# A change to a kernel

A Trainium2 kernel in Tile for eight cores. Each change is traced through the code before it is run; then its result is given, and at the end why.

## The inputs

From the reference program:

~~~python
kernel_name = 'mk_seq_preln_d1_jaxref_r4_f66671'
~~~

The reference program's inputs, by name, type and shape, before any split over the cores:

~~~text
L0_attn_x: bfloat16 [2, 2048, 256]
L0_attn_Wq: bfloat16 [256, 256]
L0_attn_bq: bfloat16 [256]
L0_attn_Wk: bfloat16 [256, 256]
L0_attn_bk: bfloat16 [256]
L0_attn_Wv: bfloat16 [256, 256]
L0_attn_bv: bfloat16 [256]
L0_attn_Wo: bfloat16 [256, 256]
L0_attn_bo: bfloat16 [256]
L0_ffn_w_gate: bfloat16 [704, 256]
L0_ffn_w_up: bfloat16 [704, 256]
L0_ffn_w_down: bfloat16 [256, 704]
~~~

## The kernel

This version passes the check below.

~~~python
import math
import numpy as np
import ml_dtypes
import concourse.bass as bass
import concourse.tile as tile
from concourse import mybir
from concourse.libnrt import get_dma_mask_from_physical, logical_to_physical_core_id
BF = mybir.dt.bfloat16
F32 = mybir.dt.float32
I32 = mybir.dt.int32
I16 = mybir.dt.int16
OP = mybir.AluOpType
AF = mybir.ActivationFunctionType
AX = mybir.AxisListType
POOL = mybir.EngineType.Pool
T = 2048
D = 256
NB = 4
GROUP8 = [list(range(8))]
NoSync = mybir.DependencyInfo(mybir.DependencyClass.NoSync, mybir.DependencyReason.DATA)
def input_shard_spec():
    return {
        "L0_attn_x": ("core_a", None, None),
        "L0_attn_Wq": (("core_b", "hbm"), None),
        "L0_attn_Wk": (("core_b", "hbm"), None),
        "L0_attn_Wv": (("core_b", "hbm"), None),
        "L0_attn_bq": (("core_b", "hbm"),),
        "L0_attn_bk": (("core_b", "hbm"),),
        "L0_ffn_w_gate": (("core_a", "core_b", "hbm"), None),
        "L0_ffn_w_up": (("core_a", "core_b", "hbm"), None),
        "L0_ffn_w_down": (("core_a", "core_b", "hbm"), None),
    }
def _consts():
    bf = ml_dtypes.bfloat16
    ident = np.eye(128, dtype=np.float32)
    perm = np.zeros((128, 128), np.float32)
    fold = np.zeros((128, 128), np.float32)
    for h in range(4):
        for r in range(16):
            perm[h * 16 + r, 32 * h + r] = 1.0
            if r < 8:
                perm[h * 16 + r + 8, 32 * h + 16 + r] = -1.0
            else:
                perm[h * 16 + r - 8, 32 * h + 16 + r] = 1.0
            fold[32 * h + r, 32 * h + r] = 1.0
            fold[32 * h + 16 + r, 32 * h + r] = 1.0
    aug = np.zeros((128, 128), np.float32)
    hsel = np.zeros((128, 128), np.float32)
    for h in range(4):
        aug[32 * h : 32 * h + 32, 32 * h + 16] = -1.125
        hsel[16 * h : 16 * h + 16, 32 * h : 32 * h + 32] = 1.0 / 16
    kk, qq = np.meshgrid(np.arange(128), np.arange(128), indexing="ij")
    neg = np.where(kk > qq, -1e30, 0.0)
    tri = np.where(kk > qq, 0.0, 1.0)
    cb = np.concatenate([ident, perm, fold, aug, neg, tri, hsel], axis=1).astype(bf)
    pos = np.arange(1, T + 1, dtype=np.float64)
    theta = 2500.0 ** (-2.0 * np.arange(8) / 16)
    rope = np.zeros((128, T), np.float64)
    for h in range(4):
        for r in range(16):
            rope[32 * h + r] = np.cos(pos * theta[r % 8])
            rope[32 * h + 16 + r] = np.sin(pos * theta[r % 8])
    cf = np.zeros((128, 6), np.float32)
    cf[16::32, 0] = 1.0
    cf[:, 1] = -0.5
    for h in range(4):
        cf[32 * h : 32 * h + 32, 2 + h % 2] = 1.0
    cf[:, 4] = 1.0 - cf[:, 0]
    first = np.concatenate([cb, cf.view(np.uint16).view(bf), rope[:, 0:512].astype(bf)], axis=1)
    grow = np.ones((128, 2, 512))
    for w in range(2):
        grow[16::32, w, :] = np.minimum(np.sqrt(2 * np.log(pos[:512])) / 3.7, 1.0)
        grow[:, w, :] *= cf[:, 2 + w : 3 + w]
    return np.ascontiguousarray(first).view(np.float32), rope[:, 512:].astype(bf), grow.astype(bf)
class _Counted:
    def __init__(self, eng, kind):
        self._eng, self._kind, self.ns = eng, kind, 0.0
    def take(self):
        ns, self.ns = self.ns, 0.0
        return ns
    def __getattr__(self, name):
        fn = getattr(self._eng, name)
        def call(*args, **kw):
            o = kw.get("out", args[0] if args else None)
            src = kw.get("in_", kw.get("in0", kw.get("rhs", o)))
            n = src.free_size() if self._kind == "pe" else max(o.free_size(), src.free_size())
            if self._kind == "pe":
                self.ns += 0.52 * (128 if name == "transpose" else n) + 5
            else:
                psum = src.space == bass.MemoryType.PSUM
                rate = 1.05
                if name == "tensor_copy" and src.dtype == BF:
                    rate = 0.52
                elif name in ("tensor_scalar", "scalar_tensor_tensor") and psum:
                    rate = 1.16
                elif name in ("tensor_scalar", "tensor_single_scalar") and src.dtype != F32:
                    rate = 0.4
                elif name == "tensor_tensor" and src.dtype == BF and kw["in1"].dtype == BF:
                    rate = 0.52 if kw["in1"].ndim == 3 and kw["in1"].shape[1] != n // 16 else 0.8
                self.ns += 68 + rate * n
            return fn(*args, **kw)
        return call
DV = 0
AHEAD = 2000
class _Thread:
    def __init__(self, gen, ready=0.0):
        self.gen, self.ready = gen, ready
def kernel(tc, ins, outs):
    nc = tc.nc
    V = _Counted(nc.vector, "dve")
    PE = _Counted(nc.tensor, "pe")
    out = outs[0]
    x = ins["L0_attn_x"]
    cb_np, rope_np, grow_np = _consts()
    cb_d = nc.inline_tensor(cb_np, name="cb")
    rope_d = nc.inline_tensor(rope_np, name="rope")
    grow_d = nc.inline_tensor(grow_np, name="grow")
    pid = nc.sync.partition_id()
    tok0 = (pid & 3) * 128
    with (
        tc.sbuf_pool(name="const", bufs=1) as cp,
        tc.sbuf_pool(name="work", bufs=2) as wp,
        tc.sbuf_pool(name="pp", bufs=6) as pp,
        tc.psum_pool(name="psS", bufs=2) as psS,
        tc.psum_pool(name="psO", bufs=1) as psO,
        tc.psum_pool(name="psM", bufs=3) as psM,
    ):
        cb_t = cp.tile([128, 710], F32, name="cb_s")
        cb = cb_t[:].bitcast(BF)
        grow = cp.tile([128, 2, 512], BF, name="grow_s")
        rope_t = cp.tile([128, T - 512], BF, name="rope_s")
        xt = [cp.tile([128, 4, D], BF, name=f"xt{j}") for j in range(NB)]
        xres = cp.tile([128, NB, D], BF, name="xres")
        wnat = cp.tile([64, 3, D], BF, name="wnat")
        bvc = cp.tile([128, 2], BF, name="bvc")
        bo2 = cp.tile([128, D], F32, name="bo2")
        bcol = cp.tile([64, 2], BF, name="bcol")
        bo_r = cp.tile([128, D], BF, name="bo_r")
        xrb = cp.tile([128, NB, D], F32, name="xrb")
        wo_n = cp.tile([128, 2, 256], BF, name="wo_n")
        wt = cp.tile([128, 688], BF, name="wt")
        vx = [cp.tile([128, 4, 4, 32], BF, name=f"vx{j}") for j in range(NB)]
        qT = [[cp.tile([128, 512], BF, name=f"qT{j}{w}") for w in range(2)] for j in range(NB)]
        kT = [cp.tile([128, 512], BF, name=f"kT{j}") for j in range(NB)]
        yall = [cp.tile([128, D], BF, name=f"yall{j}") for j in range(NB)]
        oall = [cp.tile([128, 8, D], BF, name=f"oall{j}") for j in range(NB)]
        wall = cp.tile([128, 8, 608], BF, name="wall")
        piece = cp.tile([128, 608], BF, name="piece")
        rlok = cp.tile([128, NB, 2, 16], BF, name="rlok")
        ones = cp.tile([128, 16], BF, name="ones")
        fsend = cp.tile([16, 1], F32, name="fsend")
        frecv = cp.tile([16, 8], F32, name="frecv")
        ident = cb[:, 0:128]
        perm = cb[0:64, 128:256]
        fold = cb[:, 256:384]
        augpat = cb[:, 384:512]
        hsel = cb[0:64, 768:896]
        neg = cb[:, 512:640]
        tri = cb[:, 640:768]
        cf = cb_t[:, 448:454]
        kaug, nhalf, notaug = cf[:, 0:1], cf[:, 1:2], cf[:, 4:5]
        hmask = [cf[:, 2:3], cf[:, 3:4]]
        def rope(j):
            return cb[:, 908:1420] if j == 0 else rope_t[:, j * 512 - 512 : j * 512]
        def xblk(j):
            return x[0, j * 512 : (j + 1) * 512, :].rearrange("(t p) f -> p t f", p=128)
        warm = wp.tile([128, 1], F32, name="warm")
        nc.vector.memset(warm[:], 0.0)
        nc.gpsimd.memset(ones[:], 1.0)
        wz = cp.tile([128, 512], BF, name="wz")
        nc.vector.memset(wz[:], 0.0)
        nc.scalar.activation(out=warm[:], in_=warm[:], func=AF.Exp)
        nc.sync.dma_start(out=xt[0][:], in_=xblk(0))
        nc.sync.dma_start(out=cb_t[:], in_=cb_d[:])
        for i, n in enumerate(("q", "k")):
            nc.gpsimd.dma_start(
                out=bcol[:, i : i + 1], in_=ins[f"L0_attn_b{n}"][:].rearrange("(p o) -> p o", o=1)
            )
        for i, n in ((1, "k"), (0, "q"), (2, "v")):
            nc.sync.dma_start(out=wnat[:, i, :], in_=ins[f"L0_attn_W{n}"][:, :])
        nc.sync.dma_start(out=xt[1][:], in_=xblk(1))
        nc.sync.dma_start(out=grow[:], in_=grow_d[:])
        nc.gpsimd.dma_start(out=bvc[:], in_=ins["L0_attn_bv"][:].rearrange("(k p) -> p k", k=2))
        for j in range(NB):
            (nc.gpsimd if j else nc.vector).memset(vx[j][:], 1.0)
        nc.vector.memset(wt[64:128, 0:512], 0.0)
        nc.sync.dma_start(out=wt[0:88, 0:256], in_=ins["L0_ffn_w_gate"][:, :])
        nc.sync.dma_start(out=wt[0:88, 256:512], in_=ins["L0_ffn_w_up"][:, :])
        nc.sync.dma_start(
            out=wt[:, 512:688], in_=ins["L0_ffn_w_down"][:, :].rearrange("r (c k) -> (r c) k", c=4)
        )
        nc.sync.dma_start(out=rope_t[:], in_=rope_d[:])
        nc.sync.dma_start(out=xt[2][:], in_=xblk(2))
        nc.sync.dma_start(
            out=wo_n[:], in_=ins["L0_attn_Wo"][:, :].rearrange("(a p) f -> p a f", p=128)
        )
        nc.sync.dma_start(out=xt[3][:], in_=xblk(3))
        nc.sync.dma_start(
            out=bo_r[:], in_=ins["L0_attn_bo"][:].rearrange("(o p) -> o p", o=1).to_broadcast([128, D])
        )
        for j in range(NB):
            nc.sync.dma_start(out=xres[:, j, :], in_=x[0, bass.ds(tok0 + j * 512, 128), :])
        with tc.collective(
            replica_groups=GROUP8,
            shared_outs=[wall[:], frecv[:], *[t[:] for t in yall], *[t[:] for t in oall]],
            sems=2 + 2 * NB,
        ) as cc:
            wsem, ysem, osem = cc.sems[0], cc.sems[1 : 1 + NB], cc.sems[1 + NB : 1 + 2 * NB]
            fsem = cc.sems[1 + 2 * NB]
            obank = {}
            olist = {}
            pend = []
            def stats(src, n, tag):
                st = wp.tile([128, n, 6], F32, name=f"st{tag}")
                mv = wp.tile([128, n, 2], F32, name=f"mv{tag}")
                for t in range(n):
                    V.bn_stats(out=st[:, t, :], in_=src[:, t, :])
                for t in range(n):
                    V.bn_aggr(out=mv[:, t, :], in_=st[:, t, :])
                return mv
            def rstd(mv, n, tag):
                ve = wp.tile([128, n], F32, name=f"ve{tag}")
                nc.gpsimd.tensor_scalar(
                    out=ve[:], in0=mv[:, :, 1], scalar1=1e-5, scalar2=1.0, op0=OP.add, op1=OP.mult
                )
                rs = wp.tile([128, n], F32, name=f"rs{tag}")
                nc.gpsimd.tensor_tensor(out=rs[:], in0=ve[:], in1=nhalf.to_broadcast([128, n]), op=OP.pow)
                return rs
            def normed(src, mv, rs, n, xh):
                for t in range(n):
                    V.tensor_scalar(
                        out=xh[:, t, :], in0=src[:, t, :], scalar1=mv[:, t, 0:1], scalar2=rs[:, t : t + 1],
                        op0=OP.subtract, op1=OP.mult,
                    )
            wqk = cp.tile([128, 2, 2, 128], BF, name="wqk")
            wv = cp.tile([128, 2, 64], BF, name="wv")
            bext = cp.tile([128, 3], F32, name="bext")
            augm = cp.tile([128, 128], BF, name="augm")
            def proj_weights():
                p1 = psM.tile([128, 2, 2, 128], F32, name="m")
                for i in range(2):
                    for kt in range(2):
                        PE.matmul(
                            p1[:, i, kt, :], lhsT=wnat[:, i, kt * 128 : kt * 128 + 128], rhs=perm,
                            start=True, stop=True,
                        )
                nc.scalar.copy(out=wqk[:], in_=p1[:])
                p2 = psM.tile([128, 2, 64], F32, name="m")
                for kt in range(2):
                    PE.matmul(
                        p2[:, kt, :], lhsT=wnat[:, 2, kt * 128 : kt * 128 + 128],
                        rhs=ident[0:64, 0:64], start=True, stop=True,
                    )
                nc.scalar.copy(out=wv[:], in_=p2[:])
                l1 = wp.tile([64, 1], F32, name="l1")
                V.tensor_reduce(
                    out=l1[:], in_=wnat[:, 1, :], axis=AX.X, op=OP.add, apply_absolute_value=True
                )
                ab = wp.tile([64, 1], F32, name="ab")
                V.tensor_reduce(
                    out=ab[:], in_=bcol[:, 1:2], axis=AX.X, op=OP.max, apply_absolute_value=True
                )
                ksz = wp.tile([64, 1], BF, name="ksz")
                V.scalar_tensor_tensor(
                    out=ksz[:], in0=l1[:], scalar=1.2533 / 16, in1=ab[:], op0=OP.mult, op1=OP.add
                )
                p3 = psM.tile([128, 3], F32, name="m")
                for i in range(2):
                    PE.matmul(
                        p3[:, i : i + 1], lhsT=perm, rhs=bcol[:, i : i + 1], start=True, stop=True
                    )
                PE.matmul(p3[:, 2:3], lhsT=hsel, rhs=ksz[:], start=True, stop=True)
                V.tensor_copy(out=bext[:], in_=p3[:])
                V.tensor_scalar(
                    out=augm[:], in0=augpat, scalar1=bext[:, 2:3], scalar2=None, op0=OP.mult
                )
            def project(j, act):
                mv = stats(xt[j], 4, "a")
                rs = rstd(mv, 4, "a")
                xh = wp.tile([128, 4, D], BF, name="xh")
                yield 1450
                normed(xt[j], mv, rs, 4, xh)
                yield
                if act:
                    xT = [wp.tile([128, 512], BF, name=f"xT{kt}") for kt in range(2)]
                else:
                    xT2 = wp.tile([128, 2, 512], BF, name="xT2")
                    xT = [xT2[:, 0, :], xT2[:, 1, :]]
                if act:
                    both = psS.tile([128, 2, 1024], BF, name="s")
                    pt = [both[:, 0, 0:512], both[:, 1, 0:512]]
                else:
                    both = psM.tile([128, 2, 512], BF, name="m")
                    pt = [both[:, 0, :], both[:, 1, :]]
                for t in range(4):
                    for kt in range(2):
                        PE.transpose(
                            pt[kt][:, t * 128 : t * 128 + 128], xh[:, t, kt * 128 : kt * 128 + 128], ident
                        )
                if act:
                    nc.scalar.copy(out=xT[0][:], in_=pt[0])
                    V.tensor_copy(out=xT[1][:], in_=pt[1])
                else:
                    V.tensor_copy(out=xT2[:], in_=both[:])
                yield
                trs = {}
                for i in (1, 0):
                    pq = psM.tile([128, 512], F32, name="m")
                    for kt in range(2):
                        PE.matmul(pq[:], lhsT=wqk[:, i, kt, :], rhs=xT[kt][:], start=(kt == 0), stop=(kt == 1))
                    trs[i] = wp.tile([128, 512], BF, name=f"tr{i}")
                    V.scalar_tensor_tensor(
                        out=trs[i][:], in0=pq[:], scalar=bext[:, i : i + 1],
                        in1=rope(j), op0=OP.add, op1=OP.mult,
                    )
                    if i == 1 or not act:
                        yield
                pf = psM.tile([128, 512], F32, name="m")
                PE.matmul(pf[:], lhsT=fold, rhs=trs[1][:], start=True, stop=True)
                if act:
                    nc.scalar.activation(out=kT[j][:], in_=pf[:], func=AF.Identity, bias=kaug)
                else:
                    V.tensor_scalar(out=kT[j][:], in0=pf[:], scalar1=kaug, scalar2=None, op0=OP.add)
                yield
                pf = psM.tile([128, 512], F32, name="m")
                qa = wp.tile([128, 512], BF, name="qa")
                V.tensor_single_scalar(
                    out=qa[:].bitcast(I16), in_=trs[0][:].bitcast(I16), scalar=0x7FFF, op=OP.bitwise_and
                )
                PE.matmul(pf[:], lhsT=fold, rhs=trs[0][:], start=True, stop=False)
                PE.matmul(pf[:], lhsT=augm[:], rhs=qa[:], start=False, stop=True)
                if j == 0:
                    for w in range(2):
                        V.tensor_tensor(out=qT[j][w][:], in0=pf[:], in1=grow[:, w, :], op=OP.mult)
                else:
                    qf = wp.tile([128, 512], BF, name="qf")
                    if act:
                        nc.scalar.copy(out=qf[:], in_=pf[:])
                    else:
                        V.tensor_copy(out=qf[:], in_=pf[:])
                    for w in range(2):
                        (nc.gpsimd if w or not act else V).tensor_scalar(
                            out=qT[j][w][:], in0=qf[:], scalar1=hmask[w], scalar2=0.0, op0=OP.mult, op1=OP.add
                        )
                yield
                pv = psM.tile([128, 4, 64], F32, name="m")
                for t in range(4):
                    for kt in range(2):
                        PE.matmul(
                            pv[:, t, :], lhsT=xT[kt][:, t * 128 : t * 128 + 128], rhs=wv[:, kt, :],
                            start=(kt == 0), stop=(kt == 1),
                        )
                pv = pv[:].rearrange("p t (h d) -> p t h d", h=4)
                if act:
                    nc.scalar.copy(out=vx[j][:, :, :, 0:16], in_=pv)
                else:
                    V.tensor_copy(out=vx[j][:, :, :, 0:16], in_=pv)
                projected.add(j)
                yield
            def scores(j, kt, p, additive=False):
                q0 = max(0, (kt - 4 * j) * 128)
                s = psS.tile([128, 2, 512], F32, name="s")
                for hh in range(2):
                    r = 64 * hh
                    PE.matmul(
                        s[:, hh, q0:512],
                        lhsT=kT[kt // 4][r : r + 64, (kt % 4) * 128 : (kt % 4) * 128 + 128],
                        rhs=qT[j][p][r : r + 64, q0:512], start=True, stop=(kt < 4 * j or not additive), tile_position=(r, 0),
                        skip_group_check=True,
                    )
                if kt >= 4 * j and additive:
                    for hh in range(2):
                        PE.matmul(
                            s[:, hh, q0 : q0 + 128], lhsT=ident, rhs=neg, start=False, stop=True,
                            skip_group_check=True,
                        )
                pr = pp.tile([128, 2, 512], BF, name="p")
                def exp():
                    nc.scalar.activation(out=pr[:, :, q0:512], in_=s[:, :, q0:512], func=AF.Exp, scale=0.25)
                    if kt >= 4 * j and not additive:
                        (nc.gpsimd if j == 2 and p == 0 else nc.vector).tensor_tensor(
                            out=pr[:, :, q0 : q0 + 128], in0=pr[:, :, q0 : q0 + 128],
                            in1=tri.unsqueeze(1).to_broadcast([128, 2, 128]), op=OP.mult,
                        )
                return pr, exp
            def av(send=None):
                j, kt, prs = pend.pop(0)
                q0 = max(0, (kt - 4 * j) * 128)
                last = kt == 4 * j + 3
                if kt == 0:
                    obank[j] = psO.tile([128, 512], F32, name="o")
                o = obank[j]
                lead = None
                for h in (1, 3, 0, 2):
                    mm = PE.matmul(
                        o[32 * h : 32 * h + 32, q0:512], lhsT=vx[kt // 4][:, kt % 4, h, :],
                        rhs=prs[h % 2][0][:, h // 2, q0:512], start=(kt == 0), stop=last,
                        tile_position=(0, 32 * h), skip_group_check=True,
                    )
                    if h in (0, 2):
                        tc.add_manual_dep(mm.ins, lead, NoSync, reason="the four column tiles run together")
                    lead = mm.ins.name
                if last:
                    for _ in ynorm(j, send):
                        pass
            def ynorm(j, send=None):
                with tc.high_priority():
                    yield from ynorm_body(j, send)
            def ynorm_body(j, send):
                o = obank[j]
                oT = wp.tile([128, 512], BF, name="oT")
                if j == NB - 1:
                    nc.scalar.copy(out=oT[:, 0:256], in_=o[:, 0:256])
                    V.tensor_copy(out=oT[:, 256:512], in_=o[:, 256:512])
                else:
                    V.tensor_copy(out=oT[:], in_=o[:])
                yield
                po = psO.tile([128, 4, 256], BF, name="o")
                for qt in range(4):
                    PE.transpose(po[:, qt, 0:128], oT[:, qt * 128 : qt * 128 + 128], ident)
                of = po[:, :, 0:128].rearrange("p a (h d) -> p a h d", d=32)
                rl = wp.tile([128, 16], F32, name="rl")
                lc = wp.tile([128, 16], F32, name="lc")
                V.tensor_scalar(
                    out=lc[:].rearrange("p (a h) -> p a h", a=4), in0=of[:, :, :, 16], scalar1=1e-30, scalar2=1e30, op0=OP.max, op1=OP.min
                )
                V.reciprocal(out=rl[:], in_=lc[:])
                y = wp.tile([128, 4, 64], BF, name="y")
                V.tensor_tensor(
                    out=y[:].rearrange("p a (h d) -> p a h d", d=16), in0=of[:, :, :, 0:16],
                    in1=rl[:].rearrange("p (a h) -> p a h", a=4).unsqueeze(3).to_broadcast([128, 4, 4, 16]),
                    op=OP.mult,
                )
                (send or send_y)(j, y)
                ysent.add(j)
                if send is None:
                    nc.gpsimd.tensor_scalar(
                        out=rlok[:, j, 0, :], in0=lc[:], scalar1=1e-28, scalar2=None, op0=OP.is_ge
                    )
                    nc.gpsimd.tensor_scalar(
                        out=rlok[:, j, 1, :], in0=lc[:], scalar1=1e29, scalar2=None, op0=OP.is_le
                    )
                yield
            def share_flag():
                pk = psM.tile([16, NB * 32], F32, name="m")
                PE.matmul(
                    pk[:], lhsT=ones[:], rhs=rlok[:].rearrange("p j c r -> p (j c r)"), start=True, stop=True
                )
                junk = wp.tile([16, NB * 32], F32, name="junk")
                nc.scalar.activation(out=junk[:], in_=pk[:], func=AF.Copy, accum_out=fsend[:])
                inc = cc.remote_dma_broadcast_einops(
                    frecv[:].unsqueeze(2), fsend[:], remote_sem=fsem, repeat="R p f -> S p R f"
                )
                cc.wait_inc(fsem, inc, acquire=[frecv[:]])
                yield
            def read_flag():
                tot = wp.tile([16, 1], F32, name="tot")
                nc.scalar.activation(out=junk8[:], in_=frecv[:], func=AF.Copy, accum_out=tot[:])
                bad = cp.tile([16, 1], I32, name="bad")
                nc.gpsimd.tensor_scalar(
                    out=bad[:], in0=tot[:], scalar1=8.0 * 128 * NB * 32, scalar2=None, op0=OP.is_lt
                )
                return nc.values_load(bad[0:1, 0:1], min_val=0, max_val=1)
            def targets(arm, ranks):
                res = []
                for r in ranks:
                    phys = logical_to_physical_core_id(arm.logical - arm.logical % 8 + r, arm.node_id_4)
                    res.append((phys % 8, get_dma_mask_from_physical(int(arm) % 128, phys)))
                return res
            def send_y(j, y):
                for arm in tc.SwitchCoreId([POOL], n=128):
                    me = arm.logical % 8
                    b, g = me // 4, me % 4
                    tr = []
                    for s, (pnc, _) in enumerate(targets(arm, [4 * b + s for s in range(4)])):
                        tr.append(
                            bass.RemoteDMATransfer(
                                dma_engine_mask=0xF << (4 * ((s - g) % 4)),
                                src=y[:, s, :],
                                dst=bass.Dst(
                                    yall[j][:, g * 64 : g * 64 + 64], rid=arm.pa.rid, pnc=pnc, write_sem=ysem[j].sem
                                ),
                            )
                        )
                    cc.remote_dma_fused(tr)
                cc.wait_inc(ysem[j], 16, acquire=[yall[j][:]])
            def send_o(j):
                ot = olist[j]
                for arm in tc.SwitchCoreId([POOL, mybir.EngineType.SP], n=128):
                    me = arm.logical % 8
                    ((pnc, mask),) = targets(arm, [0])
                    cc.remote_dma(
                        oall[j][:, me, :], ot[:], remote_sem=osem[j], pid=pnc, routing_id=arm.pa.rid,
                        dma_engine_mask=mask,
                    )
                    if me == 0:
                        total = 0
                        for r in range(8):
                            pr = logical_to_physical_core_id(arm.logical + r, arm.node_id_4)
                            total += bin(get_dma_mask_from_physical(pr, int(arm) % 128)).count("1")
                        cc.wait_inc(osem[j], total, acquire=[oall[j][:]])
                        for b in range(2):
                            nc.sync.dma_start(
                                out=out[b, j * 512 : j * 512 + 512, :].rearrange("(g p) f -> p g f", g=4),
                                in_=oall[j][:, 4 * b : 4 * b + 4, :],
                            )
            def quant_exact(src, nb, dst):
                v = src.rearrange("p (n e) -> p n e", e=16)
                am = wp.tile([128, nb], F32, name="wam")
                V.tensor_reduce(out=am[:], in_=v, axis=AX.X, op=OP.max, apply_absolute_value=True)
                yield
                sc = wp.tile([128, nb], F32, name="wsc")
                V.tensor_scalar(
                    out=sc[:], in0=am[:], scalar1=1.0 / 6, scalar2=1e-12, op0=OP.mult, op1=OP.max
                )
                inv = wp.tile([128, nb], F32, name="winv")
                V.reciprocal(out=inv[:], in_=sc[:])
                V.tensor_scalar(
                    out=inv[:], in0=inv[:], scalar1=1.0 - 2.0**-22, scalar2=None, op0=OP.mult
                )
                xn = wp.tile([128, nb, 16], F32, name="wxn")
                nc.gpsimd.tensor_tensor(
                    out=xn[:], in0=v, in1=inv[:].unsqueeze(2).to_broadcast([128, nb, 16]), op=OP.mult
                )
                yield 1600
                ex = wp.tile([128, nb, 16], F32, name="wex")
                V.tensor_single_scalar(
                    out=ex[:].bitcast(I32), in_=xn[:].bitcast(I32), scalar=0x7F800000, op=OP.bitwise_and
                )
                yield DV
                V.tensor_scalar(
                    out=ex[:], in0=ex[:], scalar1=1.0, scalar2=1.5 * 2.0**22, op0=OP.max, op1=OP.mult
                )
                yield
                nc.gpsimd.tensor_tensor(out=xn[:], in0=xn[:], in1=ex[:], op=OP.add)
                yield 1600
                nc.gpsimd.tensor_tensor(out=xn[:], in0=xn[:], in1=ex[:], op=OP.subtract)
                yield 1600
                mark[0] = nc.gpsimd.tensor_tensor(
                    out=dst.rearrange("p (n e) -> p n e", e=16), in0=xn[:],
                    in1=sc[:].unsqueeze(2).to_broadcast([128, nb, 16]), op=OP.mult,
                )
                yield 1600
            def quant(src, nb, dst, tag):
                v = src.rearrange("p (n e) -> p n e", e=16)
                am = wp.tile([128, nb], F32, name=f"am{tag}")
                V.tensor_reduce(out=am[:], in_=v, axis=AX.X, op=OP.max, apply_absolute_value=True)
                yield DV
                sc = wp.tile([128, nb], BF, name=f"sc{tag}")
                V.tensor_scalar(
                    out=sc[:], in0=am[:], scalar1=1.0 / 6, scalar2=1e-12, op0=OP.mult, op1=OP.max
                )
                inv = wp.tile([128, nb], BF, name=f"inv{tag}")
                yield DV
                with nc.allow_low_precision(reason="the block scale multiplies bf16 data"):
                    V.reciprocal(out=inv[:], in_=sc[:])
                yield DV
                xn = wp.tile([128, nb, 16], BF, name=f"xn{tag}")
                V.tensor_tensor(
                    out=xn[:], in0=v, in1=inv[:].unsqueeze(2).to_broadcast([128, nb, 16]), op=OP.mult
                )
                yield DV
                ex = wp.tile([128, nb, 16], BF, name=f"ex{tag}")
                V.tensor_single_scalar(
                    out=ex[:].bitcast(I16), in_=xn[:].bitcast(I16), scalar=0x7F80, op=OP.bitwise_and
                )
                yield DV
                V.tensor_scalar(
                    out=ex[:], in0=ex[:], scalar1=1.0, scalar2=96.0, op0=OP.max, op1=OP.mult
                )
                yield DV
                V.tensor_tensor(out=xn[:], in0=xn[:], in1=ex[:], op=OP.add)
                yield DV
                V.tensor_tensor(out=xn[:], in0=xn[:], in1=ex[:], op=OP.subtract)
                yield DV
                V.tensor_tensor(
                    out=dst.rearrange("p (n e) -> p n e", e=16), in0=xn[:],
                    in1=sc[:].unsqueeze(2).to_broadcast([128, nb, 16]), op=OP.mult,
                )
            def ffn_weights():
                wq = cp.tile([128, 688], BF, name="wq")
                yield from quant_exact(wt[:], 43, wq[:])
                yield
                pt = psM.tile([128, 4, 128], BF, name="m")
                for i in range(4):
                    PE.transpose(pt[:, i, 0:88], wq[0:88, i * 128 : i * 128 + 128], ident[0:88, 0:88])
                V.tensor_copy(
                    out=piece[:, 0:352].rearrange("p (i o) -> p i o", i=4), in_=pt[:, :, 0:88]
                )
                yield
                pd = psM.tile([128, 2, 128], BF, name="m")
                for hf in range(2):
                    PE.transpose(pd[0:88, hf, :], wq[:, 512 + hf * 88 : 600 + hf * 88], ident)
                nc.gpsimd.memset(piece[64:128, 352:608], 0.0)
                for hf in range(2):
                    V.tensor_copy(
                        out=piece[0:88, 352 + hf * 128 : 480 + hf * 128].rearrange("p (c r) -> p c r", c=4),
                        in_=pd[0:88, hf, :].rearrange("p (r c) -> p c r", c=4),
                    )
                inc = cc.remote_dma_broadcast_einops(
                    wall[:], piece[:], remote_sem=wsem, repeat="R p f -> S p R f"
                )
                cc.wait_inc(wsem, inc, acquire=[wall[:]])
                yield
            woT = cp.tile([128, 2, D], BF, name="woT")
            def wo_prep():
                po = psM.tile([128, 2, 2, 128], BF, name="m")
                for kt in range(2):
                    for a in range(2):
                        PE.transpose(po[:, kt, a, :], wo_n[:, a, kt * 128 : kt * 128 + 128], ident)
                V.tensor_copy(out=woT[:].rearrange("p k (a o) -> p k a o", a=2), in_=po[:])
                pb = psM.tile([128, D], F32, name="m")
                for kt in range(2):
                    PE.matmul(
                        pb[:], lhsT=bvc[:, kt : kt + 1].to_broadcast([128, 128]), rhs=woT[:, kt, :],
                        start=(kt == 0), stop=(kt == 1),
                    )
                V.tensor_tensor(out=bo2[:], in0=pb[:], in1=bo_r[:], op=OP.add)
                while mark[0] is None:
                    yield 500
                with tc.issue_after(mark[0].ins):
                    nc.gpsimd.tensor_tensor(
                        out=xrb[:], in0=xres[:], in1=bo2[:].unsqueeze(1).to_broadcast([128, NB, D]), op=OP.add
                )
                yield
            def evac2(dst, src, both):
                if both:
                    nc.scalar.copy(out=dst[:, 0, :], in_=src[:, 0, :])
                    V.tensor_copy(out=dst[:, 1, :], in_=src[:, 1, :])
                else:
                    V.tensor_copy(out=dst[:], in_=src[:])
            def ffn(j, yj=None, act=False, send=None):
                yj = yall[j] if yj is None else yj
                while j not in ysent or len(live) > 1:
                    yield 300
                live.add(j)
                yield 2500 if not act else 0
                py = psM.tile([128, 2, 128], BF, name="m")
                for kt in range(2):
                    PE.transpose(py[:, kt, :], yj[:, kt * 128 : kt * 128 + 128], ident)
                yT = wp.tile([128, 2, 128], BF, name="yT")
                evac2(yT, py, act)
                yield
                po = psM.tile([128, D], F32, name="m")
                for kt in range(2):
                    PE.matmul(po[:], lhsT=yT[:, kt, :], rhs=woT[:, kt, :], start=(kt == 0), stop=(kt == 1))
                x1 = wp.tile([128, 1, D], F32, name="x1")
                V.tensor_tensor(out=x1[:, 0, :], in0=po[:], in1=xrb[:, j, :], op=OP.add)
                x2 = wp.tile([128, 1, D], BF, name="x2")
                mv = stats(x1, 1, "b")
                rs = rstd(mv, 1, "b")
                yield 1000
                normed(x1, mv, rs, 1, x2)
                x2q = wp.tile([128, D], BF, name="x2q")
                yield from quant(x2[:, 0, :], 16, x2q[:], "x")
                yield
                pt = psM.tile([128, 2, 128], BF, name="m")
                for kt in range(2):
                    PE.transpose(pt[:, kt, :], x2q[:, kt * 128 : kt * 128 + 128], ident)
                x2T = wp.tile([128, 2, 128], BF, name="x2T")
                evac2(x2T, pt, act)
                yield
                h = wp.tile([128, 704], BF, name="h")
                while "gu" in held:
                    yield 300
                held.add("gu")
                for hf in range(2):
                    gu = []
                    for w in range(2):
                        pg = psM.tile([128, 4, 88], F32, name="m")
                        for kt in range(2):
                            o0 = w * 176 + kt * 88
                            PE.matmul(
                                pg[:], lhsT=x2T[:, kt, :], rhs=wall[:, 4 * hf : 4 * hf + 4, o0 : o0 + 88],
                                start=(kt == 0), stop=(kt == 1),
                            )
                        gu.append(pg[:].rearrange("p r i -> p (r i)"))
                    if not act:
                        yield
                    th = wp.tile([128, 352], F32, name="th")
                    with tc.high_priority():
                        nc.scalar.activation(out=th[:], in_=gu[0], func=AF.Tanh, scale=0.5)
                    if not act:
                        yield 500
                    u1 = wp.tile([128, 352], F32, name="u1")
                    V.scalar_tensor_tensor(
                        out=u1[:], in0=th[:], scalar=1.0, in1=gu[1], op0=OP.add, op1=OP.mult
                    )
                    V.scalar_tensor_tensor(
                        out=h[:, hf * 352 : hf * 352 + 352], in0=u1[:], scalar=0.5, in1=gu[0],
                        op0=OP.mult, op1=OP.mult,
                    )
                    if not act:
                        yield
                held.discard("gu")
                hq = wp.tile([128, 704], BF, name="hq")
                yield from quant(h[:], 44, hq[:], "h")
                yield
                ph = psM.tile([128, 8, 128], BF, name="m")
                for r in range(8):
                    PE.transpose(ph[0:88, r, :], hq[:, r * 88 : r * 88 + 88], ident)
                hT = wp.tile([88, 8, 128], BF, name="hT")
                if act:
                    nc.scalar.copy(out=hT[:, 0:3, :], in_=ph[0:88, 0:3, :])
                    V.tensor_copy(out=hT[:, 3:8, :], in_=ph[0:88, 3:8, :])
                else:
                    V.tensor_copy(out=hT[:], in_=ph[0:88, :, :])
                yield
                pd = psM.tile([128, 8, 32], F32, name="m")
                for t in range(8):
                    c, hf = t // 2, t % 2
                    o0 = 352 + hf * 128 + c * 32
                    PE.matmul(
                        pd[:], lhsT=hT[:, t, :], rhs=wall[0:88, :, o0 : o0 + 32], start=(t == 0), stop=(t == 7)
                    )
                ot = wp.tile([128, D], BF, name=f"ot{j}")
                V.tensor_tensor(
                    out=ot[:], in0=x1[:, 0, :], in1=pd[:].rearrange("p r o -> p (r o)"), op=OP.add
                )
                olist[j] = ot
                (send or send_o)(j)
                live.discard(j)
                yield
            junk8 = cp.tile([16, 8], F32, name="junk8")
            ysent, live, projected = set(), set(), set()
            mark = [None]
            clk = {"now": 0.0, "pe": 0.0, "dve": 0.0}
            held = set()
            urgent = []
            queue = []
            def allowed(th):
                return th.ready <= clk["now"] + AHEAD and max(clk["dve"], clk["pe"]) <= clk["now"] + AHEAD
            def advance(th):
                V.take(), PE.take()
                try:
                    extra = next(th.gen) or 0
                except StopIteration:
                    (urgent if th in urgent else queue).remove(th)
                    return
                pe, dve = PE.take(), V.take()
                t = max(clk["now"], th.ready)
                if pe:
                    clk["pe"] = t = max(clk["pe"], t) + pe + 60
                if dve:
                    clk["dve"] = t = max(clk["dve"], t) + dve
                th.ready = t + max(extra, 0) + 100
            def step():
                for lst in (urgent, queue):
                    for th in lst:
                        if allowed(th):
                            advance(th)
                            return True
                return False
            def drain(threads):
                while any(t in urgent or t in queue for t in threads):
                    drain1()
            def drain1():
                if not step():
                    clk["now"] += 100
            def start(gen):
                th = _Thread(gen, clk["now"])
                queue.append(th)
                return th
            def attention(j):
                for kt in range(4 * j + 4):
                    prs = []
                    for p in range(2):
                        with tc.high_priority():
                            prs.append(scores(j, kt, p))
                            prs[-1][1]()
                            if p == 1:
                                if pend:
                                    av()
                                pend.append((j, kt, prs))
                        PE.take()
                        n = 512 - max(0, (kt - 4 * j) * 128)
                        clk["pe"] = max(clk["pe"], clk["now"]) + 0.9 * n + 50
                        clk["now"] += 51 + 0.833 * 2 * n
                        while step():
                            pass
            def chain(*gens):
                for g in gens:
                    yield from g
            def warm_pe(n):
                wm = psM.tile([128, 512], F32, name="m")
                for _ in range(n):
                    nc.tensor.matmul(wm[:], lhsT=wz[:, 0:128], rhs=wz[:], start=True, stop=True)
            eng = mybir.EngineType
            with tc.manual_schedule(engines={eng.SP}):
                p0, p1 = start(project(0, True)), start(chain(*[project(j, j == 1) for j in range(1, NB)]))
                with tc.manual_schedule(engines={eng.DVE, eng.Pool, eng.PE, eng.Activation}):
                    w = start(ffn_weights())
                    advance(p0)
                    warm_pe(8)
                    proj_weights()
                    advance(p0)
                    warm_pe(5)
                    for th in (w, p0, w, p0, p1, p0, w, p0, w, p1, p0, p1):
                        advance(th)
                clk.update(now=0.0, pe=0.0, dve=0.0)
                p0.ready, p1.ready = 0.0, 0.0
                queue.remove(w)
                queue.insert(0, w)
                start(wo_prep())
                attention(0)
                while 1 not in projected:
                    drain1()
                f = [start(ffn(j)) for j in range(3)]
                attention(1)
                while 2 not in projected:
                    drain1()
                attention(2)
                drain([p1])
                attention(3)
                with tc.high_priority():
                    av()
                drain(urgent[:])
                f.append(start(ffn(3, act=True)))
                f.append(start(share_flag()))
                drain(f)
                flag = read_flag()
        def shift_by_max():
            ct = cp.tile([128, 4, 128], BF, name="ct")
            nc.vector.memset(ct[:], 0.0)
            for j in range(NB):
                for w in range(2):
                    nc.vector.tensor_scalar(
                        out=qT[j][w][:], in0=qT[j][w][:], scalar1=notaug, scalar2=None, op0=OP.mult
                    )
                for t in range(4):
                    mx = wp.tile([128, 4, NB], F32, name="mx")
                    for h in range(4):
                        r = 64 * (h // 2)
                        for jj in range(j + 1):
                            nk = 512 if jj < j else 128 * t + 128
                            s = psM.tile([128, 512], F32, name="m")
                            nc.tensor.matmul(
                                s[:, 0:nk], lhsT=qT[j][h % 2][r : r + 64, t * 128 : t * 128 + 128],
                                rhs=kT[jj][r : r + 64, 0:nk], start=True, stop=(jj < j), tile_position=(r, 0),
                                skip_group_check=True,
                            )
                            if jj == j:
                                nc.tensor.matmul(
                                    s[:, nk - 128 : nk], lhsT=neg, rhs=ident, start=False, stop=True,
                                    skip_group_check=True,
                                )
                            nc.vector.tensor_reduce(
                                out=mx[:, h, jj : jj + 1], in_=s[:, 0:nk], axis=AX.X, op=OP.max
                            )
                    m4 = wp.tile([128, 4], F32, name="m4")
                    nc.vector.tensor_reduce(out=m4[:], in_=mx[:, :, 0 : j + 1], axis=AX.X, op=OP.max)
                    nc.vector.tensor_scalar(
                        out=ct[:, t, 16::32], in0=m4[:], scalar1=-1.0, scalar2=None, op0=OP.mult
                    )
                pc = psM.tile([128, 512], BF, name="m")
                for t in range(4):
                    nc.tensor.transpose(pc[:, t * 128 : t * 128 + 128], ct[:, t, :], ident)
                for w in range(2):
                    row = wp.tile([128, 512], F32, name="row")
                    nc.vector.tensor_scalar(
                        out=row[:], in0=pc[:], scalar1=hmask[w], scalar2=None, op0=OP.mult
                    )
                    nc.vector.tensor_tensor(out=qT[j][w][:], in0=qT[j][w][:], in1=row[:], op=OP.add)
        def all_to_all_cores(every, mine):
            with tc.collective(replica_groups=GROUP8, shared_outs=[every[:]], sems=1) as c2:
                inc = c2.remote_dma_broadcast_einops(
                    every[:], mine[:], remote_sem=c2.sems[0], repeat="R p f -> S p R f"
                )
                c2.wait_inc(c2.sems[0], inc, acquire=[every[:]])
        def again():
            ysl = cp.tile([128, NB * 4 * 64], BF, name="ysl")
            yev = cp.tile([128, 8, NB * 4 * 64], BF, name="yev")
            osl = cp.tile([128, NB * D], BF, name="osl")
            oev = cp.tile([128, 8, NB * D], BF, name="oev")
            shift_by_max()
            def keep_y(j, y):
                nc.vector.tensor_copy(
                    out=ysl[:, j * 256 : j * 256 + 256].rearrange("p (a f) -> p a f", a=4), in_=y[:]
                )
            def keep_o(j):
                nc.vector.tensor_copy(out=osl[:, j * D : j * D + D], in_=olist[j][:])
            pend.clear()
            for j in range(NB):
                for kt in range(4 * j + 4):
                    prs = [scores(j, kt, p, True) for p in range(2)]
                    for pr in prs:
                        pr[1]()
                    pend.append((j, kt, prs))
                    av(keep_y)
            all_to_all_cores(yev, ysl)
            me = nc.vector.partition_id()
            yv = yev[:].rearrange("p (b g) (n f) -> p b g n f", b=2, f=64)
            for j in range(NB):
                yj = wp.tile([128, 4, 64], BF, name="yj")
                nc.vector.tensor_copy(
                    out=yj[:],
                    in_=yv[:, bass.ds((me >> 2) & 1, 1), :, bass.ds((me & 3) + 4 * j, 1), :].rearrange(
                        "p b g n f -> p (b g n) f"
                    ),
                )
                for _ in ffn(j, yj[:].rearrange("p g f -> p (g f)"), False, keep_o):
                    pass
            all_to_all_cores(oev, osl)
            for b in range(2):
                for g in range(4):
                    nc.sync.dma_start(
                        out=out[b].rearrange("(j g p) f -> g p j f", g=4, p=128)[g],
                        in_=oev[:, 4 * b + g, :].rearrange("p (j f) -> p j f", f=D),
                    )
        with tc.If(flag != 0):
            again()
~~~

## The check

Each version is built for the chip and then run in the instruction-level simulator with its race detector on. The run must end, and the outputs must be finite and agree with the reference within bounds. A version can fail by a data race, a semaphore race, a deadlock, NaN or inf, wrong values, a read of memory that it has not written, or a refusal by the build. The simulator fills memory that was never written with NaN and refuses most reads of bytes that still belong to an earlier tile. Tile gives a tile its slot at its first write; tiles of one tag take their slots in the order in which the code first writes them, while other ready work may be reordered; a deadlock over slots is found when the kernel is built.

## Change 1, to the kernel above

~~~diff
--- before.py
+++ after.py
@@ -275,7 +275,14 @@
                     out=augm[:], in0=augpat, scalar1=bext[:, 2:3], scalar2=None, op0=OP.mult
                 )
             def project(j, act):
-                mv = stats(xt[j], 4, "a")
+                st = wp.tile([128, 4, 6], F32, name="sta")
+                mv = wp.tile([128, 4, 2], F32, name="mva")
+                for t in range(4):
+                    V.bn_stats(out=st[:, t, :], in_=xt[j][:, t, :])
+                    if t == 1:
+                        yield
+                for t in range(4):
+                    V.bn_aggr(out=mv[:, t, :], in_=st[:, t, :])
                 rs = rstd(mv, 4, "a")
                 xh = wp.tile([128, 4, D], BF, name="xh")
                 yield 1450
@@ -286,7 +293,7 @@
                 else:
                     xT2 = wp.tile([128, 2, 512], BF, name="xT2")
                     xT = [xT2[:, 0, :], xT2[:, 1, :]]
-                if act:
+                if j == 0:
                     both = psS.tile([128, 2, 1024], BF, name="s")
                     pt = [both[:, 0, 0:512], both[:, 1, 0:512]]
                 else:
@@ -781,26 +788,33 @@
             def chain(*gens):
                 for g in gens:
                     yield from g
+            def high(gen):
+                while True:
+                    with tc.high_priority():
+                        try:
+                            v = next(gen)
+                        except StopIteration:
+                            return
+                    yield v
             def warm_pe(n):
                 wm = psM.tile([128, 512], F32, name="m")
                 for _ in range(n):
                     nc.tensor.matmul(wm[:], lhsT=wz[:, 0:128], rhs=wz[:], start=True, stop=True)
             eng = mybir.EngineType
             with tc.manual_schedule(engines={eng.SP}):
-                p0, p1 = start(project(0, True)), start(chain(*[project(j, j == 1) for j in range(1, NB)]))
+                p0, p1 = start(project(0, True)), start(chain(high(project(1, True)), project(2, False), project(3, False)))
                 with tc.manual_schedule(engines={eng.DVE, eng.Pool, eng.PE, eng.Activation}):
-                    w = start(ffn_weights())
+                    advance(p0)
                     advance(p0)
                     warm_pe(8)
                     proj_weights()
                     advance(p0)
                     warm_pe(5)
-                    for th in (w, p0, w, p0, p1, p0, w, p0, w, p1, p0, p1):
+                    for th in (p0, p1, p0, p0, p1, p0, p1, p0):
                         advance(th)
                 clk.update(now=0.0, pe=0.0, dve=0.0)
                 p0.ready, p1.ready = 0.0, 0.0
-                queue.remove(w)
-                queue.insert(0, w)
+                start(ffn_weights())
                 start(wo_prep())
                 attention(0)
                 while 1 not in projected:
~~~

### Trace

1. The hunks, in order.
   - `project`: `stats` is inlined under the same tags `sta` and `mva`, with a `yield` after the second `bn_stats`.
   - Transpose target: `if act` becomes `if j == 0`, so project(1) uses a `psM` tile (tag `m`, 128 x 2 x 512 bf16, 2 KiB, one bank) instead of `psS`.
   - `high()` is new and wraps project(1) in `tc.high_priority()`, one step at a time.
   - Prologue: `ffn_weights` leaves the manual block. p0 gets 2+1+5 advances and p1 gets 3.
   - Queue: `queue.remove(w); queue.insert(0, w)` is replaced by `start(ffn_weights())`, which appends behind p1. This affects when `mark[0]`, `xrb`, `piece`, `wall` and `wsem` are emitted.

2. Are p0's advances enough? project(0, True) now yields after half the stats, rstd, normed, transposes, tr1, kT, qT and pv: eight. The advances are eight, so `kT[0]`, `qT[0]` and `vx[0]` are emitted before `attention(0)`. `wqk`, `wv` and `bext` come from `proj_weights()`, before the fourth advance; the first use is in the fifth. That closes.

3. `sta` and `mva` have two slots. p0 and p1 take one each, and project(2) reuses p0's after its `bn_aggr` and `normed`. `mv` is requested before the new yield but first written after it, in the same order per tag. No fault.

4. Does project(1) now have ScalarE and VectorE on one bank? `nc.scalar.copy(out=xT[0][:], in_=pt[0])` and `V.tensor_copy(out=xT[1][:], in_=pt[1])` read halves of one 2 KiB bank. The Trainium skill's PSUM page says two engines reading one bank and quadrant at once collide. Both accesses are to one tile, however, and Tile orders two engines on the same bank within a tensor. The tile is consumed in the step that writes it, so `m` holds one slot more only briefly. This closes.

5. `high()` enters and leaves the context within each `next`, and `return` on StopIteration leaves it too. Python accepts this.

6. The queue hunk remains. Emission order is decided by `step()`, which takes the first allowed thread of [p0, p1, w, wo_prep, f0, f1, f2]. A thread is allowed if `ready`, `dve` and `pe` are at most now+2000. `wo_prep` writes `xrb` only after `while mark[0] is None: yield 500`, and `mark[0]` is set in w's seventh advance. `ffn` reads `xrb[:, j, :]` but never checks that it was written; it waits only on `ysent` and `live`. Can f0 now reach that read first?

7. Run the clock from zero (ns, rounded).
   - attention(0), now=904: p0 ends; p1's transposes give pe 1537, dve 1871, ready 1971. The next p1 step gives dve 3235, over 2904, so nothing else is allowed.
   - now=1808: p1 again, dve 4870.
   - now=2499: blocked.
   - now=3190: p1, dve 6148.
   - now=3667 and 4144: blocked.
   - now=4408: p1's pv step, pe 6695; `projected` gains 1.
   - now=4672: blocked.

   w has had no advance when attention(0) ends, because p1 stands before it and refills the 2000 ns window each time. f0 to f2 then start with ready 4672.

8. attention(1).
   - now=5576: p1 starts project(2) and takes both stats steps; dve 8538, ready 10088 through `yield 1450`.
   - now=6480: blocked; `av()` finishes j=0, so `ysent` gains 0.
   - now=7384: p1 is not ready; w1 (the reduce, 790 ns) gives dve 9328, w ready 9428. `wo_prep` then emits `woT` and `bo2`, finds `mark[0]` None, and leaves dve 9999.
   - now=8288 to 16312: p1 takes each opening through the rest of project(2).

   w has one of its ten advances, and f0 has none.

9. attention(2).
   - now=17480 and 18384: p1's stats for project(3); dve 20765, ready 22315; `ysent` gains 1.
   - now=19288: p1 is not ready. w2 gives dve 21105, w ready 22805. `wo_prep` polls. f0 passes its `ysent` test and yields 2500: ready 21888. f1 does the same.
   - now=20192: limit 22192; p1 and w are both beyond it. f0 emits the `py` transposes and the `yT` copy; f0 ready 22392. Its next advance reads `xrb`, with `mark[0]` still None after w2.

10. What could hold f0 back until w7? w3 and w4 cost DVE time; w5 and w6 cost none and each add 1700.
   - About now=21096, p1's normed step leaves p1 a hair beyond the limit, and w3 goes.
   - About now=23808, w4 goes; w ready 26600.
   - p1 takes the openings at about 24712 and 25616; dve 28427, p1 ready 28527.
   - now=26520, limit 28520: p1 is just out of reach. w5 puts w at 28300, w6 at 30000. w7 is over the limit. `wo_prep` polls past the limit. f0 (ready 22392, dve 28427) is allowed.

   It then emits `V.tensor_tensor(out=x1[:, 0, :], in0=po[:], in1=xrb[:, j, :], op=OP.add)`.

11. Some of these margins are only a few nanoseconds. Does the finding depend on them? If p1 takes those openings instead, w merely waits longer with f0. Once p1 gives way, w5 and w6 move w's ready time by 3400 ns from `max(now, ready)`, more than the 2000 ns window. Neither costs DVE or PE time, so the same `while step()` loop goes on to `wo_prep`'s polls and then to f0 before w7 can be allowed. The order holds with the exact margins changed.

12. Who else writes `xrb`? It is `cp.tile([128, NB, D], F32, name="xrb")`, and the only write is the `nc.gpsimd.tensor_tensor(out=xrb[:], ...)` in `wo_prep`, emitted after `mark[0]`. Tile draws dependencies from accesses in traced order. A read traced before the only write gets no wait on it; the write becomes a later overwrite of what was read. So f0 reads `xrb` unwritten, in a tile that has not even had its first write.

13. `wall` has the same hazard: its matmul read in `ffn` has no guard, and `cc.wait_inc(wsem, inc, acquire=[wall[:]])` is in w's tenth advance. It comes later in f0 than `xrb`, so it cannot be met first. In the earlier version w had five advances inside the manual block and stood at the head of the queue, which is what kept both writes ahead.

14. Forecast: the retained tags, the shared bank and the wrapper are sound. The moved `ffn_weights` delays `mark[0]`, so ffn(0) is traced reading `xrb` before its only write. The first failure is a read of never-written memory; NaN in the output would be its consequence. The builder's own reaction to a read of a tile with no slot is not printed and leaves a small chance of a refusal.

Verdict before the run: it reads memory that it has not written, or goes out of bounds (chance of passing: 5 in 100).

### Result

The version read memory that it had not written, or went out of bounds.

~~~text
concourse.bass_interp.WorkerFailure: Worker process crashed during simulation: 1 (exit code 1), 2 (exit code 1), 3 (exit code 1), 4 (exit code 1), 5 (exit code 1), 6 (exit code 1), 8 (exit code 1)
Worker 1 raised RuntimeError: Attempt to read data for sbuf tensor xrb_127 (id: 19) accessed memory that's uninitialized
(The other workers' errors are in this exception's `raised`, and on stderr.)
~~~

## Trying a fix

Steps 10 and 12 hold: `xrb_127` is the tile `xrb`, traced as `in1=xrb[:, j, :]` before its only write in `wo_prep`. Step 13's `wall` is unguarded too. `ffn` must wait until both producers are traced; its opening loop holds no tile.

~~~diff
--- before.py
+++ after.py
@@ -609,4 +609,5 @@
                 )
                 cc.wait_inc(wsem, inc, acquire=[wall[:]])
+                prepped.add("wall")
                 yield
             woT = cp.tile([128, 2, D], BF, name="woT")
@@ -629,5 +630,6 @@
                     nc.gpsimd.tensor_tensor(
                         out=xrb[:], in0=xres[:], in1=bo2[:].unsqueeze(1).to_broadcast([128, NB, D]), op=OP.add
-                )
+                    )
+                prepped.add("xrb")
                 yield
             def evac2(dst, src, both):
@@ -639,5 +641,5 @@
             def ffn(j, yj=None, act=False, send=None):
                 yj = yall[j] if yj is None else yj
-                while j not in ysent or len(live) > 1:
+                while j not in ysent or len(live) > 1 or len(prepped) < 2:
                     yield 300
                 live.add(j)
@@ -730,5 +732,5 @@
                 yield
             junk8 = cp.tile([16, 8], F32, name="junk8")
-            ysent, live, projected = set(), set(), set()
+            ysent, live, projected, prepped = set(), set(), set(), set()
             mark = [None]
             clk = {"now": 0.0, "pe": 0.0, "dve": 0.0}
~~~

Every `ffn` is now traced after the writes of `xrb`, `woT` and the wait on `wall`, whatever the clock says. Neither producer depends on an `ffn`, so the polling ends, and a waiting thread holds neither a slot nor a place in `live`. `again()` runs after both marks are set. The risk is the later interleaving of the `ffn` threads over three `psM` slots, but `live` and `held` still bound it. Chance of passing: 86 in 100.

The patched version passed the check.

The run bears out that `ffn` needed a test for the write of `xrb`; the patched version was not run on a chip. The patch cures the fault and keeps change 1. The `wall` half was not tested alone. That half waits earlier than it must: the part of `ffn` before its gate matmuls does not read `wall`, whose test could stand at `while "gu" in held:`. "Steps 10 and 12 hold" is too broad: step 10's order of advances is partly false.

## Why change 1 failed

Tile orders accesses as traced, so a read gets no wait on a write traced later. In the passing kernel w had four advances in the manual block and then stood at the queue's head, so order alone protected the read.

By the code, a chip would be harmed too (not run): VectorE would add whatever SBUF held, since the Trainium skill says engines synchronize only through semaphores.

The trace in hindsight. The forecast was right. Steps 6 to 9 decided it, and step 12 named the only writer.

Step 10 is false at "leaves p1 a hair beyond the limit, and w3 goes": p1 is ready at about 23096 against a limit of about 23098, so p1 goes. w3, w4 and w5 come only after p1 ends, and the read follows w5, not w6. Step 11 had allowed for that.

Step 13's "five advances inside the manual block" is four.

The result settles step 14's doubt: the builder accepted the read. Step 13's `wall` hazard is closed in the patched version by the same test at the head of `ffn`; no run shows it failing.

To carry over. When a generator thread is moved out of a fixed prologue or back in a cost-driven queue, list each tile whose write waits on it, and check that every reader is traced after that write, by a test in the reader or by a fixed place in the code, and not merely by the order that the cost estimates happen to give.
